# A change to a kernel

A Trainium2 kernel in raw Bass. Each change is traced through the code before it is run; then its result is given, and at the end why.

## The inputs

From the reference program:

~~~python
kernel_name = 'mk_lm_tower_d2_tok_ids1024_r4_724232'
~~~

The reference program's inputs, by name, type and shape:

~~~text
x: int32 [8, 256]
L0_tok_symbol_table: float32 [250, 256]
L0_tok_level_emb: float32 [4, 256]
L0_tok_prec_emb: float32 [7, 256]
L0_tok_scale_weights: float32 [5]
L0_tok_freq_adjust: float32 [128]
L0_tok_comb_weights: float32 [5]
L0_attn_w: float32 [256]
L0_attn_u: float32 [256]
L0_attn_mix_k: float32 [256]
L0_attn_mix_v: float32 [256]
L0_attn_mix_r: float32 [256]
L0_attn_Wk: float32 [256, 256]
L0_attn_Wv: float32 [256, 256]
L0_attn_Wr: float32 [256, 256]
L0_attn_Wo: float32 [256, 256]
L0_ffn_w1: float32 [1024, 256]
L0_ffn_conv_w: float32 [1024, 1, 3]
L0_ffn_conv_b: float32 [1024]
L0_ffn_w2: float32 [256, 1024]
L1_attn_w_attn: float32 [256, 768]
L1_attn_b_attn: float32 [768]
L1_attn_w_proj: float32 [256, 256]
L1_attn_b_proj: float32 [256]
L1_ffn_clip_x: float32 [1]
L1_ffn_clip_down: float32 [1]
L1_ffn_w_gate: float32 [704, 256]
L1_ffn_w_up: float32 [704, 256]
L1_ffn_w_down: float32 [256, 704]
~~~

## The kernel

This version passes the check below. Parts that the changes do not touch are left out, as marked.

~~~python
from contextlib import ExitStack
import numpy as np
import concourse.bass as bass
from concourse import mybir
F32, BF16, I32 = mybir.dt.float32, mybir.dt.bfloat16, mybir.dt.int32
ALU, ACT, AX = mybir.AluOpType, mybir.ActivationFunctionType, mybir.AxisListType
P = 128
B, S, D = 8, 256, 256
TT = S // P
DC = D // P
V = 250
HID, HC = 1024, 8
# ... lines 13 to 23 left out
MAGIC = 12582912.0
# ... lines 25 to 30 left out
        self.eng, self.sem, self.base, self.n, self.total = eng, sem, 0, 0, 0
# ... lines 32 to 41 left out
    def inc(self, ins):
        ins.then_inc(self.sem, 1)
        self.n += 1
    def sync(self):
        self.eng.wait_ge(self.sem, self.base + self.n)
    def step(self, ins):
        self.inc(ins)
        self.sync()
# ... lines 50 to 53 left out
def tower(nc, d, out):
    ctx = ExitStack()
    with ctx:
        def sb(name, shape, dt=F32):
            return ctx.enter_context(nc.sbuf_tensor(name, shape, dt))
        def sem(name):
            return ctx.enter_context(nc.semaphore(name))
        bank = [ctx.enter_context(nc.psum_tensor(f"bank{i}", [P, 512], F32)) for i in range(8)]
        class Arena:
            def __init__(self, tensor):
                self.tensor, self.at = tensor, 0
            def take(self, shape, dt=F32):
# ... lines 66 to 72 left out
                if len(shape) > 1:
                    names = " ".join(f"d{i}" for i in range(len(shape)))
                    ap = ap.rearrange(f"p ({names}) -> p {names}", **{f"d{i}": n for i, n in enumerate(shape)})
# ... lines 76 to 78 left out
        ident = sb("ident", [P, P])
        ident16 = sb("ident16", [P, P], BF16)
        mask = sb("mask", [P, P], BF16)
        iota = sb("iota", [P, 8])
        ones = sb("ones", [P, P])
# ... lines 84 to 86 left out
        tok_bc = tok_room[:].bitcast(I32)
        small = sb("small", [P, 16])
        sym = sb("sym", [P, 2, D])
        lev = sb("lev", [4, D])
        prec = sb("prec", [7, D])
        prec_sel = sb("prec_sel", [7, V])
        tab = sb("tab", [P, 3, 3, D], BF16)
        freqs = sb("freqs", [P, 2, P])
        posn = sb("posn", [P, TT, D])
        tok8 = sb("tok8", [8, S], I32)
        oh_lv = sb("oh_lv", [4, B * S], BF16)
# ... lines 98 to 103 left out
        work = sb("work", [P, 19872])
# ... lines 105 to 111 left out
        w1f = early.take([DC, HID])
        w2f = early.take([HC, D])
# ... lines 114 to 119 left out
        lv_row = room.take([B * S])[0:4, :]
# ... lines 121 to 126 left out
        onehot = room.take([2, S], BF16)
# ... lines 128 to 136 left out
        ternary = sb("ternary", [P, HID * D // P])
        early = Arena(ternary[:])
        w1q = early.take([DC, HID], BF16)
        w2q = early.take([HC, D], BF16)
# ... lines 141 to 143 left out
        wsum = sb("wsum", [P, 8])
# ... lines 145 to 154 left out
        hidT = room.take([HC, S + 2])
# ... lines 156 to 189 left out
        amax4 = sb("amax4", [P, B + 4])
        room.back()
        gus = sb("gus", [P, 2, FC])
        guinv = sb("guinv", [P, 2, FC])
        room.back(thresholds_at)
        guq = room.take([2, FC, D], BF16)
        gusx = sb("gusx", [P, 2, FC])
        ds = sb("ds", [P, 2, DC])
        wguT = sb("wguT", [P, DC, 2 * FC * P], BF16)
        wdT = sb("wdT", [P, FC, D], BF16)
        wdq = room.take([DC, FC * P], BF16)
        ds_row = sb("ds_row", [P, D])
        clips = sb("clips", [P, 2])
        glob = sb("glob", [P, 8])
        room.back()
        gated = room.take([FC, B * S])
        TB = 512
        xq4T = room.take([DC, TB], BF16)
        sg = room.take([2, TB])
        gq = room.take([2, FC, TB], BF16)
# ... lines 210 to 215 stand in the diff
        dve_chain = sem("dve_chain")
        act_chain = sem("act_chain")
        pool_chain = sem("pool_chain")
        lvl_done = sem("lvl_done")
        lvl_moved = sem("lvl_moved")
        ones_set = sem("ones_set")
# ... lines 222 to 227 stand in the diff
        tab_ready = sem("tab_ready")
        a_onehot = sem("a_onehot")
        a_emb = sem("a_emb")
        a_var = sem("a_var")
        a_rstd = sem("a_rstd")
        a_xn = sem("a_xn")
        a_xT = sem("a_xT")
        a_xTs = sem("a_xTs")
        a_mix = sem("a_mix")
        a_k = sem("a_k")
        a_v = sem("a_v")
        a_r = sem("a_r")
        a_t = [sem(f"a_t{i}") for i in range(4)]
        a_e = [sem(f"a_e{i}") for i in range(5)]
        a_q = sem("a_q")
        a_n = sem("a_n")
        a_rw = sem("a_rw")
        a_o = sem("a_o")
        a_h = sem("a_h")
        f_sum = sem("f_sum")
        f_mean = sem("f_mean")
        f_w = sem("f_w")
# ... lines 250 to 294 left out
        newton_chain = sem("newton_chain")
        again_chain = sem("again_chain")
        w_q8 = sem("w_q8")
        w_q8T = sem("w_q8T")
        i_col = sem("i_col")
        i_row = sem("i_row")
        i_max = sem("i_max")
        i_all = sem("i_all")
        i_x = sem("i_x")
        i_xT = sem("i_xT")
        i_xTs = sem("i_xTs")
        i_g = sem("i_g")
        i_u = sem("i_u")
        i_sg = sem("i_sg")
        i_gu = sem("i_gu")
        j_g = sem("j_g")
        j_gq = sem("j_gq")
        j_m = sem("j_m")
        j_o = sem("j_o")
        j_out = sem("j_out")
# ... lines 315 to 333 stand in the diff
                             (clips[:], d["clips"].partition_broadcast(P)), (wqk[:], d["wqk"]), (wv[:], d["wv"]),
                             (bqk[:], d["bqk"]), (v_bias[:], d["v_bias"].partition_broadcast(P)),
                             (wproj[:], d["wproj"]), (b_proj[:], d["b_proj"].partition_broadcast(P)),
                             (inv_k[:], d["inv_k"])):
                sp.dma_start(dst, src).then_inc(ld_w, 16)
            sp.wait_ge(lvl_done, 1)
            for j in range(4):
                sp.dma_start(lv_row[j:j + 1, :], lv8[:, 6, :]).then_inc(lvl_moved, 16)
            sp.wait_ge(f_h, B)
            for k in range(2):
                sp.dma_start(wguf[k], d["wgu"][:, k]).then_inc(ld_late, 16)
            out_v = out.rearrange("b (t p) n -> p (b t) n", p=P)
            for tb in range(NTB):
                sp.wait_ge(j_out, tb + 1)
                sp.dma_start(out_v[:, 4 * tb:4 * tb + 4, :], outb[:, tb % 2]).then_inc(stored[tb % 2], 16)
            for half in stored:
                sp.wait_ge(half, 16 * (NTB // 2))
        @block.gpsimd
# ... lines 352 to 357 stand in the diff
            def ternary_rsqrt(b):
                pool.wait_ge(f_var, b + 1)
                pool.tensor_tensor(rstd_f[:], veps_f[:], neg_half[:], ALU.pow).then_inc(f_rstd, 1)
            def mixer_denominator(b):
                pool.wait_ge(a_q, b + 1)
                pool.wait_ge(a_e[2], b + 1)
                pool.tensor_tensor(no[:], e3[:], q_s[:, :, 0:S], ALU.mult).then_inc(pool_chain, 1)
                pool.wait_ge(a_e[3], b + 1)
                pool.wait_ge(pool_chain, b + 1)
                pool.tensor_tensor(no[:], no[:], e4[:], ALU.add).then_inc(a_n, 1)
            mixer_rsqrt(0)
            mixer_denominator(0)
            ternary_rsqrt(0)
            mixer_rsqrt(1)
            with pool.Fori(0, B - 2) as b:
                mixer_denominator(b + 1)
                ternary_rsqrt(b + 1)
                mixer_rsqrt(b + 2)
            mixer_denominator(B - 1)
            ternary_rsqrt(B - 1)
            def attention(first):
# ... lines 379 to 381 left out
                def residual(b, i):
                    pool.wait_ge(g_q, i + 1)
                    pool.tensor_tensor(h3[:, bass.ds(b * TT, TT), :], h[:, bass.ds(b * TT, TT), :],
# ... lines 385 to 398 left out
                row_sums(first + B - 2)
                rsqrt(2 * first + 2 * B - 1)
                row_sums(first + B - 1)
                rsqrt(2 * first + 2 * B)
            attention(0)
            pool.wait_ge(g_flag, 1)
            redo = pool.value_load(flag[0:1, 0:1], min_val=0, max_val=1)
            with pool.If(redo > 0):
                attention(B)
            for tb in range(NTB):
                pool.wait_ge(j_m, tb + 1)
                pool.tensor_tensor(outb[:, tb % 2], outb[:, tb % 2], h3[:, 4 * tb:4 * tb + 4, :], ALU.add)\
                    .then_inc(j_out, 1)
        @block.scalar
        def _(act):
            c = Chain(act, act_chain)
            act.wait_ge(sm_in, 1)
            act.activation(small[:, 0:10], small[:, 0:10], ACT.Exp).then_inc(sm_exp, 1)
            act.wait_ge(ld_w, LD_W)
# ... lines 418 to 423 stand in the diff
                               ACT.Copy).then_inc(a_xTs, 1)
            def mixer_exponentials(b):
                for j, e in enumerate((e1, e2, e3, e4)):
                    act.wait_ge(a_t[j], b + 1)
                    act.activation(e[:], e[:], ACT.Exp).then_inc(a_e[j], 1)
                act.wait_ge(a_r, b + 1)
                act.activation(er[:], bank[3][:].rearrange("p (c s) -> p c s", c=DC), ACT.Exp,
                               scale=-1.0).then_inc(a_e[4], 1)
            def ternary_transposed(b):
                act.wait_ge(f_xqT, b + 1)
                act.activation(xqT[:], bank[7][:, 0:S].bitcast(BF16).rearrange("p (c s) -> p c s", c=DC),
                               ACT.Copy).then_inc(f_xqTs, 1)
                act.activation(dq_row[:], bank[7][:, S:2 * S], ACT.Copy).then_inc(f_dqr, 1)
            def silu(b):
                for m in range(HC):
                    if m % 2 == 0:
                        act.wait_ge(f_conv, b * 4 + (m // 2 + 1))
                    ins = act.activation(cv[:, m, :], bank[4 + m // 2][:, (m % 2) * S:(m % 2 + 1) * S], ACT.Silu,
                                         bias=conv[:, m, 3:4])
                ins.then_inc(f_silu, 1)
            def hidden_round(b):
                act.wait_ge(f_hs, b + 1)
                act.activation(cv[:], cv[:], ACT.Identity, bias=iota[:, 4:5]).then_inc(f_hr, 1)
            mixer_transposed(0)
            mixer_exponentials(0)
            for m in range(HC):
                for k in range(3):
                    ins = act.activation(taps[:, m, k, :], ident[:], ACT.Copy, scale=conv[:, m, k:k + 1])
# ... lines 452 to 464 left out
            def queries_keys(i):
                act.wait_ge(g_xT, i + 1)
                act.activation(xTg[:], bank[2][:].rearrange("p (c s) -> p c s", c=DC), ACT.Copy)\
                   .then_inc(g_xTs, 1)
                for first, ready, dst, scale, done in ((0, g_q, qT, ATTN_SCALE, g_qs), (2, g_k, kT_s, 1.0, g_ks)):
                    act.wait_ge(ready, i + 1)
                    for m in range(QC):
                        ins = act.activation(dst[:, m, :], bank[first + m // 2][:, (m % 2) * S:(m % 2 + 1) * S],
                                             ACT.Identity, bias=bqk[:, first // 2, m:m + 1], scale=scale)
                    ins.then_inc(done, 1)
            def scores(i, n):
                act.wait_ge(g_s, i * H + (n + 1))
                act.activation(z[:, n, :], bank[2 + n % 2][:, 0:3 * P], ACT.Copy).then_inc(g_z, 1)
# ... lines 478 to 485 left out
            def transposed(i, n):
                act.wait_ge(g_pT, i * H + (n + 1))
                act.activation(PT[:, n % 4, :], bank[n % 2][:, 0:3 * P], ACT.Copy).then_inc(g_pTs, 1)
            def outputs(i, m):
# ... lines 490 to 493 left out
                act.activation(yT[:, m, :], bank[5 + m % 2][:, 0:S], ACT.Copy).then_inc(g_ys, 1)
# ... lines 495 to 526 left out
            act.activation(clips[:], clips[:], ACT.Exp, scale=-1.0).then_inc(clip_exp, 1)
            with act.Fori(0, NTB) as tb:
                for m in range(FC):
# ... lines 530 to 532 left out
                    act.activation(sg[:, m % 2, :], bank[2 + m % 2][:], ACT.Silu, scale=gusx[:, 0, m:m + 1])\
                       .then_inc(i_sg, 1)
            for tb in range(NTB):
# ... lines 536 to 538 left out
                act.activation(gq[:, tb % 2], gated[:, :, tb * TB:(tb + 1) * TB], ACT.Identity,
                               bias=iota[:, 3:4]).then_inc(j_gq, 1)
        @block.tensor
        def _(pe_):
            pe_.wait_ge(ld_tok, LD_TOK)
            for c, n in enumerate((P, V - P)):
                mm = pe_.matmul(bank[0][0:n, c * D:(c + 1) * D], prec_sel[:, c * P:c * P + n], prec[:],
                                start=True, stop=True)
            mm.then_inc(prec_mm, 1)
            pe_.wait_ge(tab_ready, 1)
            pe_.wait_ge(ld_w, LD_W)
            def embedding(b):
                pe_.wait_ge(a_onehot, b + 1)
                for t in range(TT):
                    n = 0
                    for c, k in enumerate((P, V - P, 4)):
                        for part in range(3):
                            if c < 2:
                                lhs = onehot[0:k, c, t * P:(t + 1) * P]
                            else:
                                lhs = oh_lv[0:k, bass.ds(b * S + t * P, P)]
                            mm = pe_.matmul(bank[1][:, t * D:(t + 1) * D], lhs, tab[0:k, c, part, :],
# ... lines 561 to 563 left out
            def mixer_transposes(b):
                pe_.wait_ge(a_xn, b + 1)
                for t in range(TT):
                    for c in range(DC):
                        mm = pe_.transpose(bank[1][:, c * S + t * P:c * S + (t + 1) * P],
                                           xn[:, t, c * P:(c + 1) * P], ident[:])
# ... lines 570 to 586 left out
            def ternary_transposes(b):
# ... lines 588 to 593 left out
                for t in range(TT):
                    mm = pe_.transpose(bank[7][:, S + t * P:S + (t + 1) * P],
                                       dq[:, t:t + 1].broadcast_to([P, P]), ident[:])
                mm.then_inc(f_xqT, 1)
            def hidden(b):
                pe_.wait_ge(f_xqTs, b + 1)
                pe_.wait_ge(f_dqr, b + 1)
                for m in range(HC):
                    for c in range(DC):
                        mm = pe_.matmul(bank[4 + m // 2][:, (m % 2) * S:(m % 2 + 1) * S],
                                        w1q[:, c, m * P:(m + 1) * P], xqT[:, c, :],
# ... lines 605 to 607 left out
            def convolution(b):
                for m in range(HC):
                    if m % 2 == 0:
                        pe_.wait_ge(f_deq, b * 4 + (m // 2 + 1))
                    for k in range(3):
                        mm = pe_.matmul(bank[4 + m // 2][:, (m % 2) * S:(m % 2 + 1) * S], taps[:, m, k, :],
                                        hidT[:, m, k:k + S], start=(k == 0), stop=(k == 2))
                    if m % 2:
                        mm.then_inc(f_conv, 1)
            def token_maxima(b):
                pe_.wait_ge(f_cmax, b + 1)
                for t in range(TT):
                    mm = pe_.transpose(bank[4][:, t * P:(t + 1) * P], cmax[:, t * P:(t + 1) * P], ident[:])
                mm.then_inc(f_cmaxT, 1)
            def token_scales(b):
                pe_.wait_ge(f_s2, b + 1)
                for t in range(TT):
                    mm = pe_.transpose(bank[5][:, t * P:(t + 1) * P],
                                       qscale[:, t:t + 1].broadcast_to([P, P]), ident[:])
                mm.then_inc(f_s2r, 1)
            def ternary_output(b):
                pe_.wait_ge(f_hq, b + 1)
                for t in range(TT):
                    for m in range(HC):
                        mm = pe_.matmul(bank[0][:, t * D:(t + 1) * D], hq[:, m, t * P:(t + 1) * P],
# ... lines 633 to 643 stand in the diff
            ternary_transposes(0)
            mixer_transposes(1)
            def side_by_side(b, last):
                hidden(b)
                mixer_projections(b + 1)
                convolution(b)
                mixer_output(b + 1)
                token_maxima(b)
                if not last:
                    embedding(b + 2)
                token_scales(b)
                ternary_output(b)
                ternary_transposes(b + 1)
                if not last:
                    mixer_transposes(b + 2)
            with pe_.Fori(0, B - 2) as b:
                side_by_side(b, False)
            side_by_side(B - 2, True)
            hidden(B - 1)
            def queries_keys(i, behind):
# ... lines 664 to 666 left out
                for t in range(TT):
                    for c in range(DC):
                        mm = pe_.transpose(bank[2][:, c * S + t * P:c * S + (t + 1) * P],
                                           xn[:, t, c * P:(c + 1) * P], ident[:])
# ... lines 671 to 692 left out
            def transposed(j, n):
# ... lines 694 to 696 left out
                for k in range(3):
                    mm = pe_.transpose(bank[n % 2][:, k * P:(k + 1) * P], weights[:, n % 4, k * P:(k + 1) * P],
                                       ident[:])
# ... lines 700 to 762 left out
            for c in range(DC):
# ... lines 764 to 770 left out
                mm = pe_.transpose(bank[7][:, c * P:(c + 1) * P], ds[:, 0, c:c + 1].broadcast_to([P, P]),
                                   ident[:])
            mm.then_inc(w_q8T, 1)
            pe_.wait_ge(i_col, 1)
            pe_.transpose(bank[7][0:1, 0:P], glob[:, 3:4], ident[:]).then_inc(i_row, 1)
# ... lines 776 to 779 left out
            def turn(n):
                pe_.wait_ge(i_col, n + 1)
                pe_.transpose(bank[7][0:1, 0:P], glob[:, 3:4], ident[:]).then_inc(i_row, 1)
                pe_.wait_ge(i_max, n)
                pe_.matmul(bank[7][:, P:P + 1], ones[0:1, :], glob[0:1, 1:2], start=True, stop=True)\
                   .then_inc(i_all, 1)
            turn(1)
            def int8_transposes(tb):
                pe_.wait_ge(i_x, tb + 1)
                for t in range(4):
                    for c in range(DC):
                        mm = pe_.transpose(bank[c][:, t * P:(t + 1) * P], xr[:, t, c * P:(c + 1) * P],
                                           ident[:])
                mm.then_inc(i_xT, 1)
            def gate_up(tb, m):
# ... lines 795 to 798 left out
                for k, (first, done) in enumerate(((2, i_g), (4, i_u))):
# ... lines 800 to 805 left out
                gate_up(tb, 0)
                for m in range(1, FC):
                    if m == 2 and not last:
                        int8_transposes(tb + 1)
                    gate_up(tb, m)
            int8_transposes(0)
            with pe_.Fori(0, NTB - 1) as tb:
                gate_up_block(tb, False)
            gate_up_block(NTB - 1, True)
            turn(2)
            for tb in range(NTB):
                pe_.wait_ge(j_gq, tb + 1)
                for t in range(4):
                    for m in range(FC):
                        mm = pe_.matmul(bank[2 * tb + t // 2][:, (t % 2) * D:(t % 2 + 1) * D],
                                        gq[:, tb % 2, m, t * P:(t + 1) * P], wdT[:, m, :],
                                        start=(m == 0), stop=(m == FC - 1))
                mm.then_inc(j_o, 1)
        @block.vector
        def _(dve):
# ... lines 826 to 838 stand in the diff
                step(dve.scalar_tensor_tensor(nd, tok8[:], tok, nd, ALU.is_equal, ALU.add))
            step(dve.scalar_tensor_tensor(nd, tok8[:], 41.0, nd, ALU.is_equal, ALU.subtract))
            for tok in (93.0, 125.0):
                step(dve.scalar_tensor_tensor(nd, tok8[:], tok, nd, ALU.is_equal, ALU.add))
            step(dve.tensor_tensor_scan(lv8[:, 1, :], lv8[:, 7, :], nd, 0.0, ALU.mult, ALU.add))
            step(dve.tensor_scalar(lv8[:, 2, :], lv8[:, 1, :], 3.0, None, ALU.add))
            step(dve.tensor_tensor_scan(lv8[:, 3, :], lv8[:, 2, :], lv8[:, 1, :], 0.0, ALU.min, ALU.max))
            dve.tensor_tensor(lv8[:, 6, :], lv8[:, 3, :], lv8[:, 1, :], ALU.subtract).then_inc(lvl_done, 1)
            for g in (0, 5):
                step(dve.tensor_reduce(small[:, 10:11], small[:, g:g + 5], AX.X, ALU.max))
                step(dve.tensor_scalar(small[:, g:g + 5], small[:, g:g + 5], small[:, 10:11], None,
                                       ALU.subtract))
            dve.tensor_copy(small[:, 11:12], small[:, 10:11]).then_inc(sm_in, 1)
            step(dve.tensor_tensor(freqs[:, 0, :], freqs[:, 0, :], freqs[:, 1, :], ALU.mult))
            for t in range(TT):
                pair = arg[:, t, :].rearrange("p (f two) -> p f two", two=2)
                for k in range(2):
                    inc(dve.tensor_scalar(pair[:, :, k], freqs[:, 0, :], iota[:, t:t + 1], None, ALU.mult))
            sync()
            step(dve.tensor_scalar(rnd, arg, float(1 / (2 * np.pi)), MAGIC, ALU.mult, ALU.add))
            step(dve.tensor_scalar(rnd, rnd, MAGIC, None, ALU.subtract))
            for part in (TWO_PI_HI, TWO_PI_MID, TWO_PI_LO):
                step(dve.scalar_tensor_tensor(arg, rnd, -part, arg, ALU.mult, ALU.add))
            halves = arg.rearrange("p t (f two) -> p (t f) two", two=2)
            wrap = rnd.rearrange("p t (f two) -> p (t f) two", two=2)
            step(dve.tensor_scalar(halves[:, :, 1], halves[:, :, 1], float(np.pi / 2), None, ALU.add))
            step(dve.tensor_scalar(wrap[:, :, 1], halves[:, :, 1], float(np.pi), float(-2 * np.pi),
                                   ALU.is_gt, ALU.mult))
            step(dve.tensor_tensor(halves[:, :, 1], halves[:, :, 1], wrap[:, :, 1], ALU.add))
            pi32 = float(np.nextafter(np.float32(np.pi), np.float32(0)))
            dve.tensor_scalar(arg, arg, pi32, -pi32, ALU.min, ALU.max).then_inc(arg_ready, 1)
            dve.wait_ge(sm_exp, 1)
            for g in (0, 5):
                step(dve.tensor_reduce(small[:, 10:11], small[:, g:g + 5], AX.X, ALU.add))
# ... lines 873 to 912 stand in the diff
                inc(dve.tensor_tensor(hb, bank[1][:].rearrange("p (t n) -> p t n", t=TT), posn[:], ALU.add))
                c.sync_apart(waited)
                for t in range(TT):
                    inc(dve.bn_stats(stats[:, t, :], h[:, bass.ds(b * TT + t, 1), :]))
                c.sync_apart(waited)
                for t in range(TT):
                    inc(dve.bn_aggr(mv[:, t, :], stats[:, t, :]))
                sync()
                dve.tensor_scalar(veps[:], mv[:, :, 1], EPS, None, ALU.add).then_inc(a_var, 1)
            def mixer_norm(b):
                dve.wait_ge(a_rstd, b + 1)
                for t in range(TT):
                    xn_ins = dve.tensor_scalar(xn[:, t, :], h[:, bass.ds(b * TT + t, 1), :], mv[:, t, 0:1],
                                               rstd[:, t:t + 1], ALU.subtract, ALU.mult)
                xn_ins.then_inc(a_xn, 1)
            def mixer_mix(b):
                dve.wait_ge(a_xTs, b + 1)
                step(dve.tensor_tensor(xd[:], xT[:, :, 1:S + 1], xT[:, :, 0:S], ALU.subtract))
                for j in (0, 1, 2):
                    for m in range(DC):
# ... lines 933 to 937 left out
            def mixer_exponents(b):
# ... lines 939 to 943 left out
                for m in range(DC):
                    t1 = dve.scalar_tensor_tensor(e1[:, m, :], o_s[:, m, 0:S], wneg[:, m:m + 1],
                                                  o_s[:, m, 1:S + 1], ALU.add, ALU.subtract)
                t1.then_inc(a_t[0], 1)
                dve.tensor_tensor(e2[:], kT, o_s[:, :, 1:S + 1], ALU.subtract).then_inc(a_t[1], 1)
# ... lines 949 to 952 left out
                dve.tensor_tensor(e3[:], o_s[:, :, 0:S], no[:], ALU.subtract).then_inc(a_t[2], 1)
                for m in range(DC):
                    t4 = dve.scalar_tensor_tensor(e4[:, m, :], kT[:, m, :], cols[:, 1, m:m + 1],
                                                  no[:, m, :], ALU.add, ALU.subtract)
# ... lines 957 to 976 left out
            def mixer_gate(b):
# ... lines 978 to 980 left out
                step(dve.reciprocal(no[:], no[:]))
                dve.tensor_tensor(rw[:], n1[:], no[:], ALU.mult).then_inc(a_rw, 1)
            def mixer_residual(b):
                hb = h[:, bass.ds(b * TT, TT), :]
                dve.wait_ge(a_o, b + 1)
                inc(dve.tensor_tensor(hb, hb, bank[0][:].rearrange("p (t n) -> p t n", t=TT), ALU.add))
            def ternary_stats(b):
                sync()
                inc(dve.memset(wait_scratch[:, 14:15], 0.0))
                for t in range(TT):
                    inc(dve.bn_stats(stats_f[:, t, :], h[:, bass.ds(b * TT + t, 1), :]))
# ... lines 992 to 996 left out
            def ternary_quantise(b):
                dve.wait_ge(f_rstd, b + 1)
                for t in range(TT):
                    inc(dve.tensor_scalar(xn_f[:, t, :], h[:, bass.ds(b * TT + t, 1), :], mv_f[:, t, 0:1],
                                          rstd_f[:, t:t + 1], ALU.subtract, ALU.mult))
                sync()
                step(dve.tensor_reduce(amax[:], xn_f[:], AX.X, ALU.max, apply_absolute_value=True))
                step(dve.tensor_scalar(amax[:], amax[:], 1e-5, None, ALU.max))
                inc(dve.tensor_scalar(dq[:], amax[:], wsum[:, 6:7], None, ALU.mult))
                inc(dve.tensor_scalar(amax[:], amax[:], 1.0 / 127.0, None, ALU.mult))
                sync()
                step(dve.reciprocal(qscale[:], amax[:]))
                for t in range(TT):
                    inc(dve.tensor_scalar(xn_f[:, t, :], xn_f[:, t, :], qscale[:, t:t + 1], MAGIC,
                                          ALU.mult, ALU.add))
                sync()
                dve.tensor_scalar(xq[:], xn_f[:], MAGIC, 127.0, ALU.subtract, ALU.min).then_inc(f_xq, 1)
            def hidden_scaled(b):
                dve.wait_ge(f_dqr, b + 1)
                for g in range(4):
                    dve.wait_ge(f_hid[g], b + 1)
                    deq = dve.tensor_tensor(hidT[:, 2 * g:2 * g + 2, 1:S + 1],
# ... lines 1019 to 1021 left out
            def hidden_maxima(b):
                dve.wait_ge(f_silu, b + 1)
                dve.tensor_reduce(cmax[:], cv[:].rearrange("p m s -> p s m"), AX.X, ALU.max,
                                  apply_absolute_value=True).then_inc(f_cmax, 1)
            def hidden_scales(b):
                dve.wait_ge(f_cmaxT, b + 1)
                step(dve.tensor_reduce(amax[:], bank[4][:, 0:S].rearrange("p (t s) -> p t s", t=TT), AX.X,
                                       ALU.max))
                step(dve.tensor_scalar(amax[:], amax[:], 1e-5, 1.0 / 127.0, ALU.max, ALU.mult))
                dve.reciprocal(qscale[:], amax[:]).then_inc(f_s2, 1)
                inc(dve.tensor_scalar(dq_h[:], amax[:], wsum[:, 3:4], None, ALU.mult))
            def hidden_rescale(b):
                dve.wait_ge(f_s2r, b + 1)
                dve.tensor_tensor(cv[:], cv[:], bank[5][:, 0:S].unsqueeze(1).broadcast_to([P, HC, S]),
                                  ALU.mult).then_inc(f_hs, 1)
            def hidden_quantise(b):
                dve.wait_ge(f_hr, b + 1)
                dve.tensor_scalar(hq[:], cv[:], MAGIC, 127.0, ALU.subtract, ALU.min).then_inc(f_hq, 1)
            def ternary_residual(b):
                dve.wait_ge(f_o, b + 1)
                for t in range(TT):
                    ht = h[:, bass.ds(b * TT + t, 1), :]
# ... lines 1044 to 1070 stand in the diff
            ternary_quantise(0)
            mixer_norm(1)
            def side_by_side(b, last):
                mixer_mix(b + 1)
                hidden_scaled(b)
                mixer_exponents(b + 1)
                mixer_sums(b + 1)
                mixer_numerator(b + 1)
                mixer_gate(b + 1)
                hidden_maxima(b)
                if not last:
                    mixer_tokens(b + 2)
                hidden_scales(b)
                hidden_rescale(b)
                mixer_residual(b + 1)
                ternary_stats(b + 1)
                if not last:
                    mixer_stats(b + 2)
                hidden_quantise(b)
                ternary_quantise(b + 1)
# ... lines 1091 to 1109 left out
            def norm(c, src, dst, b, n):
                inc, sync = c.inc, c.sync
                for t in range(TT):
                    inc(dve.bn_stats(stats[:, t, :], src[:, bass.ds(b * TT + t, 1), :]))
# ... lines 1114 to 1119 left out
                for t in range(TT):
                    ins = dve.tensor_scalar(dst(t), src[:, bass.ds(b * TT + t, 1), :], mv[:, t, 0:1],
                                            rstd[:, t:t + 1], ALU.subtract, ALU.mult)
# ... lines 1123 to 1126 left out
            def full_rows(group, b):
                count = group[1] - group[0]
                with dve.Fori(0, FULL_NEWTON) as k:
                    with dve.Fori(0, count) as turn:
                        n = turn + group[0]
                        newton.at(((b * H + group[0]) * FULL_NEWTON + k * count + turn) * STEPS_NEWTON)
                        for t, lo, hi in ((0, 0, P), (1, P, 3 * P)):
                            zt = z[:, bass.ds(n, 1), lo:hi].rearrange("p a s -> p (a s)")
                            above, over_it = (flat(cdiff[:, v])[:, 0:hi - lo] for v in range(2))
                            tr = tau[:, bass.ds(2 * n + t, 1)]
                            newton.inc(dve.tensor_scalar(above, zt, tr, tr, ALU.max, ALU.subtract))
                            newton.step(dve.tensor_scalar(over_it, zt, tr, None, ALU.is_gt))
                            dve.tensor_reduce(tstep[:, 0, t:t + 1], above, AX.X, ALU.add)
                            newton.step(dve.tensor_reduce(tstep[:, 1, t:t + 1], over_it, AX.X, ALU.add))
                            newton.step(dve.reciprocal(tstep[:, 2, t:t + 1], tstep[:, 1, t:t + 1]))
                            newton.step(dve.scalar_tensor_tensor(tstep[:, 0, t:t + 1], tstep[:, 0, t:t + 1], 1.0,
                                                                 tstep[:, 2, t:t + 1], ALU.subtract, ALU.mult))
# ... lines 1144 to 1146 left out
            def candidates(i, hd):
# ... lines 1148 to 1150 left out
                for t, part in ((0, z[:, hd, 0:P]), (1, z[:, hd, P:3 * P])):
                    strided = part.rearrange("p (k c) -> p c k", c=CH)
# ... lines 1153 to 1155 left out
            def group_tau(c, group, b, general):
# ... lines 1157 to 1161 left out
                inc(dve.tensor_reduce(cs, parts, AX.X, ALU.add))
                inc(dve.tensor_reduce(ts[:, 0, :], parts[:, :, 0, :], AX.X, ALU.max))
                sync()
                step(dve.tensor_tensor_scan(flat(cs), flat(creset[:, rows]), flat(cs), 0.0, ALU.mult, ALU.add))
                step(dve.scalar_tensor_tensor(cs, cs, 1.0, crow[:, rows], ALU.subtract, ALU.mult))
                step(dve.tensor_reduce(tr, cs, AX.X, ALU.max))
                step(dve.scalar_tensor_tensor(tr, ts[:, 0, :], 1.0, tr, ALU.subtract, ALU.max))
                for _ in range(NEWTON):
                    step(dve.tensor_tensor(diff[:, 0], cd, tr.unsqueeze(2).broadcast_to(list(cd.shape)),
                                           ALU.subtract))
                    inc(dve.tensor_scalar(diff[:, 1], diff[:, 0], 0.0, None, ALU.is_gt))
                    step(dve.tensor_scalar(diff[:, 0], diff[:, 0], 0.0, None, ALU.max))
                    step(dve.tensor_reduce(ts[:, 0:2, :], diff, AX.X, ALU.add))
                    step(dve.reciprocal(ts[:, 2, :], ts[:, 1, :]))
                    step(dve.scalar_tensor_tensor(ts[:, 0, :], ts[:, 0, :], 1.0, ts[:, 2, :],
                                                  ALU.subtract, ALU.mult))
# ... lines 1178 to 1204 left out
            def residual(c, b, i, n):
                dve.wait_ge(g_pre, i + 1)
                dve.wait_ge(g_o, i + 1)
                hb = h3[:, bass.ds(b * TT, TT), :]
# ... lines 1209 to 1212 left out
                c.inc(norm(c, h3, lambda t: xn4[:, bass.ds(b * TT + t, 1), :], b, n))
                c.sync()
                dve.tensor_reduce(amax4[:, bass.ds(b, 1)], xn4[:, bass.ds(b * TT, TT), :], AX.XY, ALU.max,
                                  apply_absolute_value=True).then_inc(g_h, 1)
            def int8_weights():
                dve.wait_ge(ld_late, LD_LATE)
                for k in range(2):
                    inc(dve.tensor_reduce(gus[:, k], wguf[k], AX.X, ALU.max, apply_absolute_value=True))
                step(dve.tensor_reduce(ds[:, 0, :], wdf[:], AX.X, ALU.max, apply_absolute_value=True))
                for scale, inverse in ((gus[:], guinv[:]), (ds[:, 0, :], ds[:, 1, :])):
                    step(dve.tensor_scalar(scale, scale, 1e-30, 1.0 / 127.0, ALU.max, ALU.mult))
                    step(dve.reciprocal(inverse, scale))
                for k in range(2):
                    for n in range(FC):
                        inc(dve.tensor_scalar(wguf[k][:, n, :], wguf[k][:, n, :], guinv[:, k, n:n + 1],
                                              MAGIC, ALU.mult, ALU.add))
                for m in range(DC):
                    inc(dve.tensor_scalar(wdf[:, m, :], wdf[:, m, :], ds[:, 1, m:m + 1], MAGIC,
                                          ALU.mult, ALU.add))
                sync()
                for k in range(2):
                    dve.tensor_scalar(guq[:, k], wguf[k], MAGIC, 127.0, ALU.subtract, ALU.min)
                dve.tensor_scalar(wdq, wdf[:], MAGIC, 127.0, ALU.subtract, ALU.min).then_inc(w_q8, 1)
# ... lines 1236 to 1286 left out
            step(dve.tensor_reduce(glob[:, 0:1], ysum, AX.XY, ALU.max))
            dve.tensor_tensor(glob[:, 3:4], glob[:, 0:1], iota[:, 2:3], ALU.mult).then_inc(i_col, 1)
            dve.wait_ge(i_row, 1)
            step(dve.tensor_reduce(glob[0:1, 1:2], bank[7][0:1, 0:P], AX.X, ALU.max))
# ... lines 1291 to 1299 left out
            step(dve.reciprocal(clips[:], clips[:]))
            step(dve.tensor_scalar(clips[:], clips[:], 1.0 / 127.0, None, ALU.mult))
            def everywhere(n, src):
                step(dve.tensor_reduce(glob[:, 0:1], src, AX.X, ALU.max))
                dve.tensor_copy(glob[:, 3:4], glob[:, 0:1]).then_inc(i_col, 1)
                dve.wait_ge(i_row, n + 1)
                dve.tensor_reduce(glob[0:1, 1:2], bank[7][0:1, 0:P], AX.X, ALU.max).then_inc(i_max, 1)
# ... lines 1307 to 1310 left out
            step(dve.reciprocal(glob[:, 5:6], glob[:, 4:5]))
            step(dve.tensor_scalar(gusx[:], gus[:], glob[:, 4:5], None, ALU.mult))
            def int8_activations(c, tb):
                c.step(dve.tensor_scalar(xr, xn4[:, bass.ds(tb * 4, 4), :], glob[:, 5:6], 127.0, ALU.mult, ALU.min))
                dve.tensor_scalar(xr, xr, -128.0, MAGIC, ALU.max, ALU.add).then_inc(i_x, 1)
            def keep_transposed(tb):
                dve.wait_ge(i_xT, tb + 1)
                for m in range(DC):
                    ins = dve.tensor_scalar(xq4T[:, m, :], bank[m][:], MAGIC, None, ALU.subtract)
                ins.then_inc(i_xTs, 1)
            def gate(tb):
                for m in range(FC):
                    dve.wait_ge(i_u, tb * FC + (m + 1))
                    dve.wait_ge(i_sg, tb * FC + (m + 1))
                    dve.scalar_tensor_tensor(gated[:, m, bass.ds(tb * TB, TB)], bank[4 + m % 2][:],
                                             gusx[:, 1, m:m + 1], sg[:, m % 2, :], ALU.mult, ALU.mult)\
                       .then_inc(i_gu, 1)
            def gated_maximum(c, tb):
                dve.wait_ge(i_gu, tb * FC + FC)
                c.inc(dve.tensor_reduce(amax4[:, bass.ds(tb, 1)], gated[:, :, bass.ds(tb * TB, TB)], AX.XY,
                                        ALU.max, apply_absolute_value=True))
# ... lines 1332 to 1350 left out
            step(dve.reciprocal(glob[:, 7:8], glob[:, 6:7]))
# ... lines 1352 to 1362 left out
            for tb in range(NTB):
                gt = gated[:, :, tb * TB:(tb + 1) * TB]
                step(dve.tensor_scalar(gt, gt, glob[:, 7:8], 127.0, ALU.mult, ALU.min))
                dve.tensor_scalar(gt, gt, -128.0, MAGIC, ALU.max, ALU.add).then_inc(j_g, 1)
# ... lines 1367 to 1372 left out
def _constants():
# ... lines 1374 to 1381 left out
    sel = np.zeros((7, V), np.float32)
    for tok, i in ids.items():
        sel[i, tok] = 1.0
    iota = np.zeros((P, 8), np.float32)
    iota[:, 0] = np.arange(P)
    iota[:, 1] = np.arange(P) + P
    iota[HD::SLOT, 2] = 1.0
    iota[:, 3] = -MAGIC
    iota[:, 4] = MAGIC
# ... lines 1391 to 1394 left out
    return {
        "pe": np.ascontiguousarray(pe.reshape(5, TT, P, D).transpose(2, 0, 1, 3)),
        "math_freq": (base * np.float32(1.25)).astype(np.float32),
        "prec_sel": sel, "inv_k": inv_k, "iota": iota, "ident": np.eye(P, dtype=np.float32),
# ... lines 1399 to 1419 left out
def _layout(i):
    sym = np.zeros((2, P, D), np.float32)
    sym.reshape(2 * P, D)[:V] = i["L0_tok_symbol_table"]
    cols = np.stack([i["L0_attn_" + n].reshape(DC, P).T for n in ("w", "u", "mix_k", "mix_v", "mix_r")], 1)
    wkvr = np.stack([_chunks(np.ascontiguousarray(i["L0_attn_" + n].T)) for n in ("Wk", "Wv", "Wr", "Wo")], 1)
    return {
        "x": i["x"], "comb": i["L0_tok_comb_weights"], "scale": i["L0_tok_scale_weights"],
        "freq": i["L0_tok_freq_adjust"], "sym": sym, "lev": i["L0_tok_level_emb"], "prec": i["L0_tok_prec_emb"],
# ... lines 1428 to 1447 left out
~~~

## The check

Each version is built for the chip and then run in the instruction-level simulator with its race detector on. The run must end, and the outputs must be finite and agree with the reference within bounds. A version can fail by a data race, a semaphore race, a deadlock, NaN or inf, wrong values, a read of memory that it has not written, or a refusal by the build. The simulator fills memory that was never written with NaN and refuses most reads of bytes that still belong to an earlier tile. The race detector takes semaphore waits and drains, with what follows from them, as order. Queue order serves between TensorE's matmuls and transposes, except in the row-tile case below; on another engine it does not order a compute instruction's write after an earlier compute instruction's read, whatever the distance. It also counts as data races, when nothing orders them, two engines on one PSUM bank and 32-partition quadrant, reads included; two matmuls from different row tiles of one tiling mode into one bank and quadrant; and two Pool instructions in which different Q7 cores both read or both write the same 16 partitions, the cores being counted from each operand's start partition. A wait on an engine's compute instruction covers its earlier compute instructions. Most reads of SBUF or PSUM bytes last written under another tensor's name are refused, padding included.

## Change 1, to the kernel above

~~~diff
--- before.py
+++ after.py
@@ -210,6 +210,7 @@
         outb = room.take([2, 4, D])
         xr = outb[:, 0]
         NTB = B * S // TB
+        ld_small = sem("ld_small")
         ld_tok = sem("ld_tok")
         ld_w = sem("ld_w")
         ld_late = sem("ld_late")
@@ -222,6 +223,9 @@
         prec_mm = sem("prec_mm")
         sm_in = sem("sm_in")
         sm_exp = sem("sm_exp")
+        sm_ready = sem("sm_ready")
+        pe_scaled = sem("pe_scaled")
+        pe_chain = sem("pe_chain")
         arg_ready = sem("arg_ready")
         sin_done = sem("sin_done")
         wexp = sem("wexp")
@@ -315,19 +319,19 @@
         clip_exp = sem("clip_exp")
         stored = [sem("stored_even"), sem("stored_odd")]
         block = ctx.enter_context(nc.Block())
-        LD_TOK, LD_W, LD_LATE = 16 * 13, 16 * 15, 16 * 2
+        LD_SMALL, LD_TOK, LD_W, LD_LATE = 16 * 6, 16 * 7, 16 * 15, 16 * 2
         @block.sync
         def _(sp):
-            for dst, src in ((tok8[:], d["x"]),
-                             (tok_bc, d["x"].rearrange("b s -> (b s)").partition_broadcast(P)),
+            for dst, src in ((tok8[:], d["x"]), (iota[:], d["iota"]),
                              (small[:, 0:5], d["comb"].partition_broadcast(P)),
                              (small[:, 5:10], d["scale"].partition_broadcast(P)),
-                             (iota[:], d["iota"]),
+                             (freqs[:, 0, :], d["freq"].partition_broadcast(P)),
+                             (freqs[:, 1, :], d["math_freq"].partition_broadcast(P))):
+                sp.dma_start(dst, src).then_inc(ld_small, 16)
+            for dst, src in ((prec[:], d["prec"]), (prec_sel[:], d["prec_sel"]),
                              (sym[:], d["sym"].rearrange("c p n -> p c n")),
-                             (lev[:], d["lev"]), (prec[:], d["prec"]), (prec_sel[:], d["prec_sel"]),
-                             (freqs[:, 0, :], d["freq"].partition_broadcast(P)),
-                             (freqs[:, 1, :], d["math_freq"].partition_broadcast(P)),
-                             (pe, d["pe"]), (ident[:], d["ident"])):
+                             (lev[:], d["lev"]), (pe, d["pe"]), (ident[:], d["ident"]),
+                             (tok_bc, d["x"].rearrange("b s -> (b s)").partition_broadcast(P))):
                 sp.dma_start(dst, src).then_inc(ld_tok, 16)
             for dst, src in ((cols[:], d["cols"]), (wkvr[:], d["wkvr"]), (mask32, d["mask"]), (w1f[:], d["w1"]), (w2f[:], d["w2"]),
                              (conv[:], d["conv"]), (wdf[:], d["wd"]),
@@ -352,6 +356,11 @@
         def _(pool):
             pool.memset(neg_half[:], -0.5).then_inc(ones_set, 1)
             pool.wait_ge(ones_set, 1)
+            for k in range(1, 5):
+                pool.wait_ge(pe_scaled, k + 1)
+                if k >= 2:
+                    pool.wait_ge(pe_chain, k - 1)
+                pool.tensor_tensor(pe[:, 0], pe[:, 0], pe[:, k], ALU.add).then_inc(pe_chain, 1)
             def mixer_rsqrt(b):
                 pool.wait_ge(a_var, b + 1)
                 pool.tensor_tensor(rstd[:], veps[:], neg_half[:], ALU.pow).then_inc(a_rstd, 1)
@@ -418,6 +427,9 @@
             act.activation(wneg[:], cols[:, 0, :], ACT.Exp).then_inc(wexp, 1)
             act.wait_ge(arg_ready, 1)
             act.activation(rnd, arg, ACT.Sin).then_inc(sin_done, 1)
+            act.wait_ge(sm_ready, 1)
+            for k in range(5):
+                act.activation(pe[:, k], pe[:, k], ACT.Copy, scale=small[:, 5 + k:6 + k]).then_inc(pe_scaled, 1)
             def mixer_transposed(b):
                 act.wait_ge(a_xT, b + 1)
                 act.activation(xT[:, :, 1:S + 1], bank[1][:].rearrange("p (c s) -> p c s", c=DC),
@@ -633,11 +645,12 @@
                                         w2q[:, m, :], start=(m == 0), stop=(m == HC - 1))
                 mm.then_inc(f_o, 1)
             embedding(0)
+            pe_.wait_ge(f_sum, 1)
+            pe_.matmul(bank[7][:, 0:2], ones[:], wsum[:, 0:2], start=True, stop=True).then_inc(f_mean, 1)
             mixer_transposes(0)
+            pe_.wait_ge(ld_w, LD_W)
             mixer_projections(0)
             mixer_output(0)
-            pe_.wait_ge(f_sum, 1)
-            pe_.matmul(bank[7][:, 0:2], ones[:], wsum[:, 0:2], start=True, stop=True).then_inc(f_mean, 1)
             pe_.wait_ge(f_w, 1)
             pe_.wait_ge(f_taps, 1)
             embedding(1)
@@ -826,13 +839,17 @@
             c = Chain(dve, dve_chain)
             step, inc, sync = c.step, c.inc, c.sync
             waited = wait_scratch[:, 0:1]
+            def mixer_tokens(b):
+                tok = tok_bc[:, bass.ds(b * S, S)]
+                inc(dve.tensor_scalar(onehot[:, 0, :], tok, iota[:, 0:1], None, ALU.is_equal))
+                dve.tensor_scalar(onehot[:, 1, :], tok, iota[:, 1:2], None, ALU.is_equal).then_inc(a_onehot, 1)
             inc(dve.memset(ones[:], 1.0))
             inc(dve.memset(xT[:], 0.0))
             inc(dve.memset(p_s[:], 0.0))
             inc(dve.memset(q_s[:], 0.0))
             inc(dve.memset(o_s[:], NEG))
             inc(dve.memset(lv8[:, 7, :], 1.0))
-            dve.wait_ge(ld_tok, LD_TOK)
+            dve.wait_ge(ld_small, LD_SMALL)
             nd = lv8[:, 0, :]
             step(dve.tensor_scalar(nd, tok8[:], 40.0, None, ALU.is_equal))
             for tok in (91.0, 123.0):
@@ -873,40 +890,46 @@
                 step(dve.reciprocal(small[:, 10:11], small[:, 10:11]))
                 step(dve.tensor_scalar(small[:, g:g + 5], small[:, g:g + 5], small[:, 10:11], None, ALU.mult))
             step(dve.tensor_scalar(small[:, 12:13], small[:, 1:2], 0.2, None, ALU.mult))
-            step(dve.tensor_scalar(small[:, 13:14], small[:, 2:3], 0.15, None, ALU.mult))
-            step(dve.tensor_scalar(small[:, 14:15], small[:, 3:4], 0.1, None, ALU.mult))
+            inc(dve.tensor_scalar(small[:, 13:14], small[:, 2:3], 0.15, None, ALU.mult))
+            dve.tensor_scalar(small[:, 14:15], small[:, 3:4], 0.1, None, ALU.mult).then_inc(sm_ready, 1)
+            dve.wait_ge(sm_ready, 1)
+            dve.wait_ge(ld_tok, LD_TOK)
             dve.wait_ge(prec_mm, 1)
             for j, n in enumerate((P, V - P)):
-                step(dve.tensor_scalar(posn[0:n, 0, :], bank[0][0:n, j * D:(j + 1) * D], small[0:n, 12:13],
-                                       None, ALU.mult))
-                step(dve.scalar_tensor_tensor(sym[0:n, j, :], sym[0:n, j, :], small[0:n, 4:5],
-                                              posn[0:n, 0, :], ALU.mult, ALU.add))
-            step(dve.tensor_scalar(lev[:], lev[:], small[0:4, 13:14], None, ALU.mult))
-            for j, (n, src) in enumerate(((P, sym[:, 0, :]), (V - P, sym[0:V - P, 1, :]), (4, lev[:]))):
-                for part in range(3):
-                    step(dve.tensor_copy(tab[0:n, j, part, :], src))
-                    if part < 2:
-                        step(dve.tensor_tensor(src, src, tab[0:n, j, part, :], ALU.subtract))
-            step(dve.tensor_scalar(posn[:], pe[:, 0], small[:, 5:6], None, ALU.mult))
-            for k in range(1, 5):
-                step(dve.scalar_tensor_tensor(posn[:], pe[:, k], small[:, 5 + k:6 + k], posn[:],
-                                              ALU.mult, ALU.add))
-            step(dve.tensor_scalar(posn[:], posn[:], small[:, 14:15], None, ALU.mult))
+                inc(dve.tensor_scalar(posn[0:n, j, :], bank[0][0:n, j * D:(j + 1) * D], small[0:n, 12:13],
+                                      None, ALU.mult))
+            sync()
+            for j, n in enumerate((P, V - P)):
+                inc(dve.scalar_tensor_tensor(sym[0:n, j, :], sym[0:n, j, :], small[0:n, 4:5],
+                                             posn[0:n, j, :], ALU.mult, ALU.add))
+            inc(dve.tensor_scalar(lev[:], lev[:], small[0:4, 13:14], None, ALU.mult))
+            sync()
+            tables = ((P, sym[:, 0, :]), (V - P, sym[0:V - P, 1, :]), (4, lev[:]))
+            for part in range(3):
+                for j, (n, src) in enumerate(tables):
+                    inc(dve.tensor_copy(tab[0:n, j, part, :], src))
+                sync()
+                if part < 2:
+                    for j, (n, src) in enumerate(tables):
+                        inc(dve.tensor_tensor(src, src, tab[0:n, j, part, :], ALU.subtract))
+                    sync()
+            dve.wait_ge(lvl_moved, 64)
+            inc(dve.tensor_scalar(oh_lv[:], lv_row, iota[0:4, 0:1], None, ALU.is_equal))
+            sync()
+            mixer_tokens(0)
+            dve.memset(wait_scratch[:, 15:16], 0.0).then_inc(tab_ready, 1)
+            dve.wait_ge(pe_chain, 4)
+            step(dve.tensor_scalar(posn[:], pe[:, 0], small[:, 14:15], None, ALU.mult))
             dve.wait_ge(sin_done, 1)
             step(dve.scalar_tensor_tensor(posn[:], rnd, small[:, 0:1], posn[:], ALU.mult, ALU.add))
-            dve.wait_ge(lvl_moved, 64)
-            dve.tensor_scalar(oh_lv[:], lv_row, iota[0:4, 0:1], None, ALU.is_equal).then_inc(tab_ready, 1)
+            inc(dve.memset(hidT[:, :, 0:1], 0.0))
+            inc(dve.memset(hidT[:, :, S + 1:S + 2], 0.0))
             dve.wait_ge(wexp, 1)
             step(dve.tensor_scalar(wneg[:], wneg[:], -1.0, None, ALU.mult))
             for m in range(DC):
                 step(dve.tensor_scalar(decay[:, m, :], xT[:, m, 1:S + 1], wneg[:, m:m + 1], None, ALU.add))
             inc(dve.tensor_copy(ident16[:], ident[:]))
             inc(dve.tensor_copy(mask[:], mask32))
-            inc(dve.memset(hidT, 0.0))
-            def mixer_tokens(b):
-                tok = tok_bc[:, bass.ds(b * S, S)]
-                inc(dve.tensor_scalar(onehot[:, 0, :], tok, iota[:, 0:1], None, ALU.is_equal))
-                dve.tensor_scalar(onehot[:, 1, :], tok, iota[:, 1:2], None, ALU.is_equal).then_inc(a_onehot, 1)
             def mixer_stats(b):
                 hb = h[:, bass.ds(b * TT, TT), :]
                 dve.wait_ge(a_emb, b + 1)
@@ -1044,27 +1067,27 @@
                     last = dve.scalar_tensor_tensor(ht, bank[0][:, t * D:(t + 1) * D], dq_h[:, t:t + 1], ht,
                                                     ALU.mult, ALU.add)
                 last.then_inc(f_h, 1)
-            mixer_tokens(0)
+            dve.tensor_reduce(wsum[:, 0:1], w1f[:], AX.XY, ALU.add, apply_absolute_value=True)
+            dve.tensor_reduce(wsum[:, 1:2], w2f[:], AX.XY, ALU.add,
+                              apply_absolute_value=True).then_inc(f_sum, 1)
             mixer_stats(0)
             mixer_norm(0)
+            dve.wait_ge(f_mean, 1)
+            step(dve.tensor_scalar(wsum[:, 2:4], bank[7][:, 0:2], 1.0 / (HID * D), 1e-5, ALU.mult, ALU.max))
+            step(dve.reciprocal(wsum[:, 4:6], wsum[:, 2:4]))
+            step(dve.tensor_scalar(wsum[:, 6:8], wsum[:, 2:4], 1.0 / 127.0, None, ALU.mult))
             mixer_mix(0)
+            def ternary_weights(w, wq, j):
+                step(dve.tensor_scalar(w[:], w[:], wsum[:, 4 + j:5 + j], MAGIC, ALU.mult, ALU.add))
+                step(dve.tensor_scalar(w[:], w[:], MAGIC, 1.0, ALU.subtract, ALU.min))
+                return dve.tensor_scalar(wq[:], w[:], -1.0, None, ALU.max)
+            inc(ternary_weights(w1f, w1q, 0))
             mixer_exponents(0)
             mixer_sums(0)
             mixer_numerator(0)
             mixer_gate(0)
+            ternary_weights(w2f, w2q, 1).then_inc(f_w, 1)
             mixer_residual(0)
-            dve.tensor_reduce(wsum[:, 0:1], w1f[:], AX.XY, ALU.add, apply_absolute_value=True)
-            dve.tensor_reduce(wsum[:, 1:2], w2f[:], AX.XY, ALU.add,
-                              apply_absolute_value=True).then_inc(f_sum, 1)
-            dve.wait_ge(f_mean, 1)
-            step(dve.tensor_scalar(wsum[:, 2:4], bank[7][:, 0:2], 1.0 / (HID * D), 1e-5, ALU.mult, ALU.max))
-            step(dve.reciprocal(wsum[:, 4:6], wsum[:, 2:4]))
-            step(dve.tensor_scalar(wsum[:, 6:8], wsum[:, 2:4], 1.0 / 127.0, None, ALU.mult))
-            for j, (w, wq) in enumerate(((w1f, w1q), (w2f, w2q))):
-                step(dve.tensor_scalar(w[:], w[:], wsum[:, 4 + j:5 + j], MAGIC, ALU.mult, ALU.add))
-                step(dve.tensor_scalar(w[:], w[:], MAGIC, 1.0, ALU.subtract, ALU.min))
-                wi = dve.tensor_scalar(wq[:], w[:], -1.0, None, ALU.max)
-            wi.then_inc(f_w, 1)
             ternary_stats(0)
             mixer_tokens(1)
             mixer_stats(1)
~~~

### Trace

1. Hunks, in order.
 - Semaphores: adds `ld_small`, `sm_ready`, `pe_scaled`, `pe_chain`.
 - SP: the 13 token loads split into 6 on `ld_small` and 7 on `ld_tok`. `pe` and `ident` stay on `ld_tok`.
 - Pool: four in-place adds into `pe[:, 0]`.
 - ACT: five in-place scalings of `pe[:, k]` by `small[:, 5+k]`.
 - PE: the `f_mean` matmul into bank 7 moves before `mixer_transposes(0)`, with one more `ld_w` wait.
 - DVE start: `mixer_tokens` is defined earlier; the first wait becomes `ld_small`.
 - DVE tables: batched steps, `posn` planes 0 and 1 as scratch, `oh_lv` and `onehot` earlier, `tab_ready` on a memset, and only the edges of `hidT` cleared.
 - DVE weights: sums, means and ternary weights are interleaved with the first mixer block.

2. Load counts. The first loop holds tok8, iota, two halves of small and two halves of freqs, which is 6 and agrees with `16 * 6`. The second holds prec, prec_sel, sym, lev, pe, ident and tok_bc, which is 7 and agrees with `16 * 7`. `LD_W` is unchanged at 15. Each wait asks for the full total of its own semaphore, so no partial count is relied on.

3. DVE after `dve.wait_ge(ld_small, LD_SMALL)`. Up to `sm_ready` it reads tok8, small, freqs and iota, all in the first loop. The level scan uses only lv8 and tok8. Then `dve.wait_ge(ld_tok, LD_TOK)` precedes sym, lev and the token copies, and `prec_mm` precedes bank 0. DVE's own reads are covered.

4. Does the PE order deadlock? PE does `embedding(0)` after `tab_ready` and `ld_w`, then waits `f_sum`. DVE reaches the two reductions without needing any later PE result: `lvl_moved` comes from SP, `pe_chain` from Pool, `sin_done` and `wexp` from ACT. Then `f_sum` is 1, PE posts `f_mean`, DVE does `mixer_stats(0)` and `mixer_norm(0)`, and PE goes on to `mixer_transposes(0)`. ACT's wait on `sm_ready` is met before DVE waits on `pe_chain`. No cycle is visible.

5. Pool adds. k=1 waits `pe_scaled` 2, so planes 0 and 1 are scaled. k=2 waits 3 and `pe_chain` 1; k=3 waits 4 and 2; k=4 waits 5 and 3. DVE waits `pe_chain` 4 before `step(dve.tensor_scalar(posn[:], pe[:, 0], small[:, 14:15], ...))`. The accumulation chain closes with four increments. Sum, then factor 0.1·weight, gives the same product as before apart from rounding.

6. Who orders the ACT scaling after the load of `pe`? The write is `sp.dma_start(dst, src).then_inc(ld_tok, 16)` for `(pe, d["pe"])`. The reader and rewriter is `act.activation(pe[:, k], pe[:, k], ACT.Copy, scale=small[:, 5 + k:6 + k])`. ACT's waits before it, all printed, are `sm_in`, `ld_w`, `arg_ready` and `sm_ready`.
 - `sm_in` and `arg_ready` come from DVE work that now follows only `ld_small`.
 - `sm_ready` is posted by `dve.tensor_scalar(small[:, 14:15], ...)`, and `dve.wait_ge(ld_tok, LD_TOK)` stands two lines after that post. `prec_mm`, the PE event that follows `ld_tok`, is also waited for later.
 - `sm_exp`, which DVE waits for earlier, comes from ACT after `sm_in` alone.
 So none of them carries `ld_tok`.

7. Does `ld_w` carry it? Those 15 loads are issued by SP after the seven `ld_tok` loads. The Trainium skill's DMA page states that completion is not FIFO per issuing engine: a later DMA's full count does not show that an earlier DMA landed on its other engines. Its ordering note concerns writes from one SDMA engine, and a small later load may use fewer engines. SP waits on nothing between the two loops. The `ld_w` total therefore does not stand in for the `ld_tok` wait as a general order. In the earlier code ACT's `sm_in` came after DVE's `ld_tok` wait, and the only reader of `pe` was DVE; the split removes that edge just as ACT becomes a user of `pe`. This is a read and a write of `pe` with nothing ordering them after its DMA. In time the bytes have probably landed, because 15 further loads complete first, so NaN is less likely than a report of the unordered pair.

8. `hidT` edges. They are now cleared before the `wexp` wait and before `mask32` is copied. Could they overwrite `mask32`? Formerly the copy of `mask32` and `memset(hidT)` were adjacent with no sync; an overlap would have been an unordered write after a read, so the passing version implies they are disjoint. The interior is written by `hidden_scaled` at columns 1 to 256 before the convolution reads columns 0 to 257. The edges 0 and 257 are cleared. This closes.

9. `onehot` is now written before `pe[:, 0]` and `rnd` have been used. `onehot` comes from `room`; the takes of `pe`, `arg` and `rnd` and any `room.back` between are left out, so an overlap can be neither shown nor excluded. The reuse of `lv_row` is safe either way because of `sync()` after `oh_lv`.

10. `tab` batching. Copies for three tables are followed by `sync()`, then subtractions and `sync()`. `posn[0:n, j, :]` has j of 0 and 1 with TT=2, in bounds; it is consumed and synced before `posn[:]` is rewritten. `tab_ready` sits on a later DVE instruction, so its wait covers `tab`, `oh_lv` and `onehot`.

11. Bank 7 and weights. `ones` and `wsum` precede `f_sum` on DVE. DVE reads bank 7 after `f_mean`. The next printed bank 7 writes are in `ternary_transposes`, whose first lines are left out, but its input comes from the later `ternary_quantise(0)`. `w1f` is read after `wexp`, which ACT posts after `ld_w`. Each in-place ternary stage uses `step`, and `f_w` on the last covers `w1q` too. These close.

12. Weighing. The one fault on printed lines is in step 6: ACT touches `pe` without any path from `ld_tok`. It holds on every schedule as a missing order, though the values would probably be right. The remaining doubt is whether the detector credits SP's queue order from `ld_w`; the cited page says that completion is not FIFO per issuing engine. The possible `onehot` overlap in step 9 would be the same kind of failure. The forecast is a data race on `pe`.

Verdict before the run: it fails with a data race (chance of passing: 22 in 100).

### Result

The version passed the check.

## Why change 1 passed

A near version failed with a data race:

~~~text
RaceCondition: Single-core race (core 0)
WRITE(work) without proper synchronization with prior op WRITE(work) which is Activation instruction #5, but this WRITE is only synchronized with Activation instructions through #1.
Prior Instruction I-298 : ACT Activation out=[dt.float32@work_set+13312:[[19872, 128], [1, 512]]] in=[dt.float32@work_set+13312:[[19872, 128], [1, 512]], 0, dt.float32@small_set+6:[[16, 128], [1, 1]], 0] func=ActivationFunctionType.Copy  update:S[pe_scaled]++1
Current Instruction I-3139 : DVE Memset wait:S[dve_chain]>=61 out=[dt.float32@work_set+13312:[[19872, 128], [258, 8]]] mode=Const constant=0  update:S[dve_chain]++1
~~~

From that version to this one:

~~~diff
--- before.py
+++ after.py
@@ -917,6 +917,4 @@
             inc(dve.tensor_scalar(oh_lv[:], lv_row, iota[0:4, 0:1], None, ALU.is_equal))
             sync()
-            inc(dve.memset(hidT[:, :, 0:1], 0.0))
-            inc(dve.memset(hidT[:, :, S + 1:S + 2], 0.0))
             mixer_tokens(0)
             dve.memset(wait_scratch[:, 15:16], 0.0).then_inc(tab_ready, 1)
@@ -925,4 +923,6 @@
             dve.wait_ge(sin_done, 1)
             step(dve.scalar_tensor_tensor(posn[:], rnd, small[:, 0:1], posn[:], ALU.mult, ALU.add))
+            inc(dve.memset(hidT[:, :, 0:1], 0.0))
+            inc(dve.memset(hidT[:, :, S + 1:S + 2], 0.0))
             dve.wait_ge(wexp, 1)
             step(dve.tensor_scalar(wneg[:], wneg[:], -1.0, None, ALU.mult))
~~~

The easiest place to break is `hidT`. It and `pe` share `work`: the message puts ACT's output at `work_set+13312`, scaled by `small_set+6`, so it is plane `pe[:, 1]`. The edge memset starts at the same offset with `[258, 8]`. The 8 × 258 = 2064 floats of `hidT` therefore span planes 1 to 4 (4 × 512 = 2048), and the edge memsets write into each of them.

In the near version the edge memsets stood before `mixer_tokens(0)`. By then DVE knew ACT only through `sm_exp`, Activation #1, while the plane-1 scaling is #5.

Here they follow `dve.wait_ge(pe_chain, 4)`. Pool's last add waits `pe_scaled` 5 and has read plane 4, so that wait covers every ACT write and Pool read of these planes. The rule is the check's: another engine's accesses need a wait, and the message applies it.

The other risk is ACT's access to `pe` without waiting `ld_tok`. ACT does wait `act.wait_ge(ld_w, LD_W)`, whose loads SP issues later. The check states that a wait on an engine's compute instruction covers its earlier compute instructions; these loads are DMAs, so that rule does not account for the clean run. The Trainium skill's DMA page states that completion is not FIFO per issuing engine, and a later load on fewer engines shows nothing about the others. It also states that a semaphore increment lands only after every earlier write from its SDMA engine, so a later load that uses all 16 engines would carry `pe`; this likely accounts for the clean run. No chip run is shown.

The trace in hindsight. Step 7 went wrong: "The `ld_w` total therefore does not stand in for the `ld_tok` wait". As a general rule the DMA page supports that, though the step did not ask whether one of the 15 loads uses all 16 engines. SP issues all seven `ld_tok` loads before the `ld_w` loads, so a later load that uses all 16 engines likely gave the checker its order. Step 12's "holds on every schedule" falls with it.

On overlaps, step 8 asked only whether the `hidT` memsets could hit `mask32`. It never tested them against the new ACT and Pool accesses to `pe`, the overlap that the near run exposes. The question was visible: the old full `memset(hidT)` came after all uses of `pe`, and `dve.wait_ge(pe_chain, 4)` is the line to quote.

Step 9's possible `onehot` overlap raised no report in the passing run.

To carry over. When work on an arena buffer moves to other engines, check that each later overwrite of those bytes follows a wait on the new engines' last access. For a DMA covered only by a later DMA's wait, judge the checker's rule and the chip's completion rule separately.
